# A change to a kernel

A Trainium2 kernel in Tile for eight cores. Each change is traced through the code before it is run; then its result is given, and at the end why.

## The inputs

From the reference program:

~~~python
kernel_name = 'mk_xattn_ffn_d1_seqx_r2_b9cb98'
~~~

The reference program's inputs, by name, type and shape, before any split over the cores:

~~~text
x: bfloat16 [16, 512, 512]
ctx_1024: bfloat16 [16, 120, 512]
L0_xattn_Wq: bfloat16 [512, 512]
L0_xattn_Wk: bfloat16 [512, 512]
L0_xattn_Wv: bfloat16 [512, 512]
L0_xattn_Wo: bfloat16 [512, 512]
L0_ffn_w_gate: bfloat16 [1536, 512]
L0_ffn_w_up: bfloat16 [1536, 512]
L0_ffn_w_down: bfloat16 [512, 1536]
~~~

## The kernel

This version passes the check below.

~~~python
import numpy as np
from concourse import mybir, bass
from concourse.libnrt import PhysicalAddress, logical_to_physical_core_id, get_dma_mask_from_physical
A = mybir.AluOpType
AF = mybir.ActivationFunctionType
AX = mybir.AxisListType
ET = mybir.EngineType
BF = mybir.dt.bfloat16
F32 = mybir.dt.float32
I16 = mybir.dt.int16
U16 = mybir.dt.uint16
G8 = [list(range(8))]
MESH = ("core_a", "core_b", "hbm")
QMAX = 32767.0
MAGIC = 12582912.0
SHIFT = 2.0 ** -33
def input_shard_spec():
    return {
        "x": (MESH, None, None),
        "ctx_1024": (MESH, None, None),
        "L0_ffn_w_gate": (MESH, None),
        "L0_ffn_w_up": (MESH, None),
        "L0_ffn_w_down": (MESH, None),
    }
def _consts():
    ident = np.eye(128, dtype=np.float32)
    J = np.zeros((128, 128), np.float32)
    for i in range(64):
        J[2 * i, 2 * i + 1] = -1.0
        J[2 * i + 1, 2 * i] = 1.0
    sel = np.zeros((128, 2, 32), np.float32)
    bsel = np.zeros((128, 2, 128), np.float32)
    for g in range(2):
        sel[:120, g, g] = SHIFT
        sel[:120, g, 2:] = SHIFT
        for r in range(4):
            bsel[32 * r + g, g, 32 * r:32 * r + 32] = 1.0
    inv = 10000.0 ** (-np.arange(0, 32, 2, dtype=np.float64) / 32)
    ang = np.arange(512)[None, :] * inv[(np.arange(128) % 32) // 2][:, None]
    parts = [ident, J.T, J, sel.reshape(128, -1), bsel.reshape(128, -1), np.cos(ang), np.sin(ang)]
    return np.concatenate(parts, 1).astype(mybir.dt.np(BF))
def kernel(tc, ins, outs):
    nc = tc.nc
    V, S, P, T = nc.vector, nc.scalar, nc.gpsimd, nc.tensor
    out = outs[0][:, :, :].flatten_outer_dims()
    with tc.sbuf_pool(name="mem", bufs=1) as mem, tc.sbuf_pool(name="small", bufs=1) as sm:
        _body(tc, nc, V, S, P, T, ins, out, mem, sm)
def _body(tc, nc, V, S, P, T, ins, out, mem, sm):
    uid = [0]
    def st(cols, dt=F32):
        uid[0] += 1
        return sm.tile([128, cols], dt, name="sc%d" % uid[0])
    def at(kb, shape, dt, name, bufs=1):
        return mem.tile(shape, dt, name=name, offset=int(kb * 1024), bufs=bufs)
    CW = 128 * 3 + 64 + 256 + 1024
    cst = at(0, [128, CW], BF, "cst")
    ident, JT, J = cst[:, 0:128], cst[:, 128:256], cst[:, 256:384]
    sel = cst[:, 384:448].rearrange("p (g c) -> p g c", g=2)
    bsel = cst[:, 448:704].rearrange("p (g c) -> p g c", g=2)
    cosT, sinT = cst[:, 704:1216], cst[:, 1216:1728]
    identf = sm.tile([128, 128], F32, name="identf")
    onesf = sm.tile([128, 128], F32, name="onesf")
    eps = sm.tile([128, 1], F32, name="eps")
    V.memset(eps[:], 1e-5)
    V.memset(onesf[:], 1.0)
    x1 = at(4, [128, 8, 512], BF, "x1")
    WgT = at(12, [128, 4, 1536], BF, "WgT")
    WuT = at(24, [128, 4, 1536], BF, "WuT")
    WdT = at(36, [128, 8, 12, 64], BF, "WdT")
    hT = at(48, [128, 4, 1024], BF, "hT")
    hmax = at(154, [128, 2, 512], BF, "hmax")
    def exchange(vals, nv, ppool, ptag):
        uid[0] += 1
        e = sm.tile([128, 8, nv], F32, name="ex%d" % uid[0])
        with tc.collective(replica_groups=G8, shared_outs=[e[:]], sems=1) as cc:
            (r,) = cc.sems
            inc = cc.remote_dma_broadcast_einops(e[:], vals[:], remote_sem=r, repeat="R p f -> S p R f")
            cc.wait_inc(r, inc, acquire=[e[:]])
        m = st(nv)
        V.tensor_reduce(out=m[:], in_=e[:].rearrange("p r f -> p f r"), axis=AX.X, op=A.max)
        d = sm.tile([128, nv, 128], F32, name="exd%d" % uid[0])
        for j in range(nv):
            V.tensor_scalar(out=d[:, j, :], in0=identf[:], scalar1=m[:, j:j + 1], scalar2=None, op0=A.mult)
        pt = ppool.tile([128, 2, 512], F32, name="pex", tag=ptag)
        for j in range(nv):
            T.matmul(pt[:, 0, 128 * j:128 * j + 128], lhsT=onesf[:], rhs=d[:, j, :], start=True, stop=True)
        res = st(nv)
        V.tensor_reduce(out=res[:], in_=pt[:, 0, 0:128 * nv].rearrange("p (f n) -> p f n", f=nv), axis=AX.X, op=A.max)
        return res
    def ts(out_, in_, s1, op0, s2=None, op1=None):
        if op1 is None:
            V.tensor_scalar(out=out_, in0=in_, scalar1=s1, scalar2=None, op0=op0)
        else:
            V.tensor_scalar(out=out_, in0=in_, scalar1=s1, scalar2=s2, op0=op0, op1=op1)
    with tc.psum_pool(name="psa", bufs=3) as psa, tc.psum_pool(name="pso", bufs=1) as pso, \
            tc.manual_schedule(engines={ET.PE, ET.Activation, ET.DVE, ET.Pool, ET.SP}):
        S.preload_act_table_set("natural_log_exp_and_others")
        tab = nc.inline_tensor(_consts(), name="cst_table")
        xt = at(56, [128, 8, 512], BF, "xt")
        xl = ins["x"][:, :, :].flatten_outer_dims().rearrange("(t p) d -> p t d", p=128)
        cx = at(96, [128, 2, 512], BF, "cx")
        Wt = {n: at(kb, [128, 4, 512], BF, n) for n, kb in (("Wq", 80), ("Wk", 84), ("Wv", 88), ("Wo", 92))}
        wg = at(168, [128, 2, 512], BF, "wg")
        wu = at(170, [128, 2, 512], BF, "wu")
        wd = at(172, [128, 768], BF, "wd")
        def load_x(i):
            nc.sync.dma_start(out=xt[:, 2 * i:2 * i + 2, :], in_=xl[:, 2 * i:2 * i + 2, :])
        def load_w(n):
            nc.sync.dma_start(out=Wt[n][:], in_=ins["L0_xattn_" + n][:, :].rearrange("(k p) e -> p k e", p=128))
        load_x(0)
        nc.sync.dma_start(out=cst[:, 0:128], in_=tab[:, 0:128])
        load_x(1)
        nc.sync.dma_start(out=cx[0:120], in_=ins["ctx_1024"][:, :, :].rearrange("b s d -> s b d"))
        load_w("Wk")
        load_w("Wq")
        nc.sync.dma_start(out=cst[:, 128:CW], in_=tab[:, 128:CW])
        load_x(2)
        load_x(3)
        load_w("Wv")
        nc.sync.dma_start(out=wg[0:96], in_=ins["L0_ffn_w_gate"][:, :].rearrange("(a p) d -> p a d", p=96))
        nc.sync.dma_start(out=wu[0:96], in_=ins["L0_ffn_w_up"][:, :].rearrange("(a p) d -> p a d", p=96))
        for i in range(2):
            nc.sync.dma_start(out=wd[64 * i:64 * i + 64, :], in_=ins["L0_ffn_w_down"][:, 768 * i:768 * i + 768])
        load_w("Wo")
        def psA():
            return psa.tile([128, 2, 512], F32, name="pA", tag="a")
        warm_in = at(148, [128, 512], BF, "warm_in")
        V.memset(warm_in[:], 0.0)
        def warm(p_, n):
            for _ in range(n):
                T.matmul(p_, lhsT=warm_in[:, 0:128], rhs=warm_in[:, 0:p_.shape[1]], start=True, stop=True)
        def stats(srcs):
            uid[0] += 1
            bs = sm.tile([128, 2, 6], F32, name="bs%d" % uid[0])
            mv = sm.tile([128, 2, 2], F32, name="mv%d" % uid[0])
            for j in range(2):
                V.bn_stats(out=bs[:, j, :], in_=srcs[j])
            for j in range(2):
                V.bn_aggr(out=mv[:, j, :], in_=bs[:, j, :])
            nm, ln, rs = st(2), st(2), st(2)
            ts(nm[:], mv[:, :, 0], -1.0, A.mult)
            S.activation(out=ln[:], in_=mv[:, :, 1], func=AF.Ln, bias=eps[:, 0:1])
            S.activation(out=rs[:], in_=ln[:], func=AF.Exp, scale=-0.5)
            return nm, rs
        def apply(src, dst, i, co):
            for j in range(2):
                ts(dst[:, 2 * i + j, :], src[:, 2 * i + j, :], co[0][:, j:j + 1], A.add, co[1][:, j:j + 1], A.mult)
        def transpose_pair(src, i, dst, eng):
            pt = psa.tile([128, 2, 4, 128], BF, name="ptr", tag="a")
            for j in range(2):
                for k in range(4):
                    T.transpose(pt[:, j, k, :], src[:, 2 * i + j, 128 * k:128 * k + 128], ident)
            o_ = dst[:, :, 256 * i:256 * i + 256].rearrange("p k (j c) -> p j k c", j=2)
            if eng is S:
                S.activation(out=o_, in_=pt[:], func=AF.Copy)
            else:
                V.tensor_copy(out=o_, in_=pt[:])
        def xtile(i):
            return [xt[:, 2 * i + j, :] for j in range(2)]
        xn = at(64, [128, 8, 512], BF, "xn")
        xnT = at(72, [128, 4, 1024], BF, "xnT")
        cT = at(98, [128, 4, 2, 120], BF, "cT")
        kraw = at(54, [128, 4, 2, 120], BF, "kraw")
        k1 = at(100, [128, 4, 2, 120], BF, "k1")
        k2 = at(102, [128, 4, 2, 120], BF, "k2")
        krj = at(104, [128, 2, 4, 2, 120], BF, "krj")
        Vt = at(108, [128, 2, 512], BF, "Vt")
        t1 = [[at(110 + 4 * b + 2 * m, [128, 2, 512], BF, "t1_%d%d" % (b, m)) for m in range(2)] for b in range(2)]
        t2 = [[at(118 + 4 * b + 2 * m, [128, 2, 512], BF, "t2_%d%d" % (b, m)) for m in range(2)] for b in range(2)]
        def k_pair(mp):
            pk = psA()
            for j in range(2):
                for k in range(4):
                    T.matmul(pk[:, j, 0:240], lhsT=Wt["Wk"][:, k, 128 * (2 * mp + j):128 * (2 * mp + j) + 128], rhs=cT[:, k, :, :], start=k == 0, stop=k == 3)
            S.activation(out=kraw[:, 2 * mp:2 * mp + 2, :, :], in_=pk[:, :, 0:240].rearrange("p j (b c) -> p j b c", b=2), func=AF.Copy)
        def k_rope(mp):
            for tb, dst in ((cosT, k1), (sinT, k2)):
                V.tensor_tensor(out=dst[:, 2 * mp:2 * mp + 2, :, :].rearrange("p m b c -> p (m b) c"), in0=kraw[:, 2 * mp:2 * mp + 2, :, :].rearrange("p m b c -> p (m b) c"), in1=tb[:, None, 0:120].broadcast_to([128, 4, 120]), op=A.mult)
        def k_merge(m):
            pk = psA()
            T.matmul(pk[:, 0, 0:240], lhsT=ident, rhs=k1[:, m, :, :], start=True, stop=False)
            T.matmul(pk[:, 0, 0:240], lhsT=JT, rhs=k2[:, m, :, :], start=False, stop=True)
            T.matmul(pk[:, 1, 0:240], lhsT=J, rhs=k1[:, m, :, :], start=True, stop=False)
            T.matmul(pk[:, 1, 0:240], lhsT=ident, rhs=k2[:, m, :, :], start=False, stop=True)
            S.activation(out=krj[:, :, m, :, :].rearrange("p a b c -> p a (b c)"), in_=pk[:, :, 0:240], func=AF.Copy)
        def q_pair(b, mp, pq=None):
            qb = at(126 + 4 * b + 2 * mp, [128, 2, 512], BF, "qb_%d%d" % (b, mp))
            pq = pq or psA()
            for j in range(2):
                m = 2 * mp + j
                for k in range(4):
                    T.matmul(pq[:, j, :], lhsT=Wt["Wq"][:, k, 128 * m:128 * m + 128], rhs=xnT[:, k, 512 * b:512 * b + 512], start=k == 0, stop=k == 3)
            S.activation(out=qb[:], in_=pq[:], func=AF.Copy)
            return qb
        def q_rope(b, mp, qb):
            V.tensor_tensor(out=t1[b][mp][:], in0=qb[:], in1=cosT[:, None, :].broadcast_to([128, 2, 512]), op=A.mult)
            V.tensor_tensor(out=t2[b][mp][:], in0=qb[:], in1=sinT[:, None, :].broadcast_to([128, 2, 512]), op=A.mult)
        wv_, qs_ = {}, {}
        def quant_scale(w, np_, nblk, n):
            wv = w[0:np_].rearrange("p a d -> p (a d)") if len(w.shape) == 3 else w[0:np_]
            wv_[n] = wv.rearrange("p (n c) -> p n c", c=32)
            am = sm.tile([128, nblk], F32, name=n + "am")
            V.tensor_reduce(out=am[0:np_], in_=wv_[n], axis=AX.X, op=A.max, apply_absolute_value=True)
            ts(am[0:np_], am[0:np_], 1.0 / 7.0, A.mult, 1e-12, A.max)
            ri = sm.tile([128, nblk], F32, name=n + "ri")
            V.reciprocal(out=ri[0:np_], in_=am[0:np_])
            qs_[n] = am, ri
        def quant_rows(np_, nblk, n):
            am, ri = qs_[n]
            q = at({"g": 48, "u": 50, "d": 52}[n], [128, nblk, 32], I16, "wq" + n)
            P.tensor_tensor(out=q[0:np_], in0=wv_[n], in1=ri[0:np_, :, None].broadcast_to([np_, nblk, 32]), op=A.mult)
            r = at({"g": 174, "u": 176, "d": 178}[n], [128, nblk, 32], BF, "wr" + n)
            P.tensor_tensor(out=r[0:np_], in0=q[0:np_], in1=am[0:np_, :, None].broadcast_to([np_, nblk, 32]), op=A.mult)
            return r
        def gather(dst, src, pat):
            with tc.collective(replica_groups=G8, shared_outs=[dst], sems=1) as cc:
                (r,) = cc.sems
                inc = cc.remote_dma_broadcast_einops(dst, src, remote_sem=r, repeat=pat)
                cc.wait_inc(r, inc, acquire=[dst])
        def gather_gu(r, dst, n):
            r = r[:].rearrange("p n c -> p (n c)").rearrange("p (a d) -> p a d", a=2)
            pt = psa.tile([128, 4, 256], BF, name="pwt", tag="a")
            for a in range(2):
                for k in range(4):
                    T.transpose(pt[:, k, 96 * a:96 * a + 96], r[0:96, a, 128 * k:128 * k + 128], ident[0:96, 0:96])
            wT = at({"g": 181.5, "u": 183}[n], [128, 4, 192], BF, "wT" + n)
            V.tensor_copy(out=wT[:], in_=pt[:, :, 0:192])
            gather(dst[:], wT[:], "R p k c -> S p k (R c)")
        def gather_d(r):
            r = r[:].rearrange("p n c -> p (n c)")
            pt = psa.tile([128, 6, 2, 64], BF, name="pwt", tag="a")
            for i in range(6):
                T.transpose(pt[:, i, :, :], r[:, 128 * i:128 * i + 128], ident)
            wT = at(180, [128, 12, 64], BF, "wTd")
            V.tensor_copy(out=wT[:].rearrange("p (h i) c -> p i h c", h=2), in_=pt[:])
            gather(WdT[:], wT[:], "R p i c -> S p R i c")
        attnT = at(72, [128, 4, 1024], BF, "attnT")
        scs, es, Obs, Dps = {}, {}, {}, {}
        def scores(b, g):
            sc = [psA() for _ in range(2)]
            for kk, tt, first in ((0, t1, True), (1, t2, False)):
                for r in range(4):
                    T.matmul(sc[r // 2][0:120, r % 2, :], lhsT=krj[32 * r:32 * r + 32, kk, g, b, :], rhs=tt[b][g // 2][32 * r:32 * r + 32, g % 2, :], start=first, stop=not first, tile_position=(32 * r, 0))
            scs[b, g] = sc
        def expo(b, g):
            es[b, g] = []
            for j in range(2):
                e = at(156, [128, 2, 512], BF, "e", 6)
                S.activation(out=e[0:120], in_=scs[b, g][j][0:120], func=AF.Exp, scale=32.0 ** -0.5)
                es[b, g].append(e)
        def pv_(b, g, eng):
            if g % 2 == 0:
                Dps[b, g // 2] = pso.tile([128, 512], F32, name="Dp")
            Dp = Dps[b, g // 2]
            Op = pso.tile([128, 512], F32, name="Op")
            for r in range(4):
                h = 4 * g + r
                T.matmul(Op[32 * r:32 * r + 32, :], lhsT=Vt[0:120, b, 32 * h:32 * h + 32], rhs=es[b, g][r // 2][0:120, r % 2, :], start=True, stop=True, tile_position=(0, 32 * r))
            for r in range(4):
                T.matmul(Dp[32 * r:32 * r + 32, :], lhsT=sel[0:120, g % 2, :], rhs=es[b, g][r // 2][0:120, r % 2, :], start=g % 2 == 0, stop=g % 2 == 1, tile_position=(0, 32 * r))
            Obs[b, g] = at(134 + 4 * b + g, [128, 512], BF, "Ob%d_%d" % (b, g))
            if eng is S:
                S.activation(out=Obs[b, g][:], in_=Op[:], func=AF.Copy)
            else:
                V.tensor_copy(out=Obs[b, g][:], in_=Op[:])
        def recip(b, gp):
            l = at(142, [128, 512], F32, "rD", 2)
            S.activation(out=l[:], in_=Dps[b, gp][:], func=AF.Ln)
            rb = at(146, [128, 512], BF, "rDb", 2)
            S.activation(out=rb[:], in_=l[:], func=AF.Exp, scale=-1.0)
            return rb
        def normalise(b, gp, rb):
            pr = psA()
            for j in range(2):
                T.matmul(pr[:, j, :], lhsT=bsel[:, j, :], rhs=rb[:], start=True, stop=True)
            for j in range(2):
                V.tensor_tensor(out=attnT[:, 2 * gp + j, 512 * b:512 * b + 512], in0=pr[:, j, :], in1=Obs[b, 2 * gp + j][:], op=A.mult)
        h_ = at(64, [128, 8, 512], BF, "h_")
        def project(po, i, ks):
            for j in range(2):
                for k in ks:
                    T.matmul(po[:, j, :], lhsT=attnT[:, k, 128 * (2 * i + j):128 * (2 * i + j) + 128], rhs=Wt["Wo"][:, k, :], start=k == 0, stop=False)
                if ks[-1] == 3:
                    T.matmul(po[:, j, :], lhsT=ident, rhs=xt[:, 2 * i + j, :], start=False, stop=True)
        def residual(po, i):
            S.activation(out=x1[:, 2 * i:2 * i + 2, :], in_=po[:], func=AF.Copy)
            return stats([po[:, j, :] for j in range(2)])
        def absmax(i):
            if i == 0:
                ts(hmax[:].bitcast(U16), h_[:, 0:2, :].bitcast(U16), 0x7fff, A.bitwise_and)
                return
            ab = at(150, [128, 2, 512], BF, "ab", 2)
            ts(ab[:].bitcast(U16), h_[:, 2 * i:2 * i + 2, :].bitcast(U16), 0x7fff, A.bitwise_and)
            V.tensor_tensor(out=hmax[:], in0=hmax[:], in1=ab[:], op=A.max)
        pw = psA()
        warm(pw[:, 0, :], 7)
        co = {0: stats(xtile(0))}
        pt = psa.tile([128, 4, 256], BF, name="pct", tag="a")
        for b in range(2):
            for k in range(4):
                T.transpose(pt[:, k, 128 * b:128 * b + 120], cx[0:120, b, 128 * k:128 * k + 128], ident[0:120, 0:120])
        V.tensor_copy(out=identf[:], in_=ident)
        co[1] = stats(xtile(1))
        apply(xt, xn, 0, co[0])
        V.tensor_copy(out=cT[:], in_=pt[:].rearrange("p k (b c) -> p k b c", b=2)[:, :, :, 0:120])
        transpose_pair(xn, 0, xnT, S)
        apply(xt, xn, 1, co[1])
        k_pair(0)
        transpose_pair(xn, 1, xnT, V)
        k_pair(1)
        qb0 = q_pair(0, 0)
        k_rope(0)
        k_rope(1)
        q_rope(0, 0, qb0)
        for m in range(4):
            k_merge(m)
            if m == 1:
                co[2] = stats(xtile(2))
        scores(0, 0)
        pv = psA()
        for b in range(2):
            for k in range(4):
                T.matmul(pv[0:120, b, :], lhsT=cT[:, k, b, :], rhs=Wt["Wv"][:, k, :], start=k == 0, stop=k == 3)
        expo(0, 0)
        S.activation(out=Vt[0:120], in_=pv[0:120], func=AF.Copy, scale=SHIFT)
        qb1 = q_pair(0, 1)
        apply(xt, xn, 2, co[2])
        co[3] = stats(xtile(3))
        q_rope(0, 1, qb1)
        apply(xt, xn, 3, co[3])
        scores(0, 1)
        expo(0, 1)
        transpose_pair(xn, 2, xnT, V)
        transpose_pair(xn, 3, xnT, V)
        pv_(0, 0, V)
        quant_scale(wg, 96, 32, "g")
        quant_scale(wu, 96, 32, "u")
        quant_scale(wd, 128, 24, "d")
        rg = quant_rows(96, 32, "g")
        ru = quant_rows(96, 32, "u")
        rd = quant_rows(128, 24, "d")
        scores(0, 2)
        expo(0, 2)
        qb0 = q_pair(1, 0)
        pv_(0, 1, V)
        q_rope(1, 0, qb0)
        scores(0, 3)
        rb = recip(0, 0)
        expo(0, 3)
        qb1 = q_pair(1, 1)
        pv_(0, 2, V)
        q_rope(1, 1, qb1)
        normalise(0, 0, rb)
        scores(1, 0)
        expo(1, 0)
        gather_gu(rg, WgT, "g")
        pv_(0, 3, V)
        scores(1, 1)
        rb = recip(0, 1)
        expo(1, 1)
        gather_gu(ru, WuT, "u")
        pv_(1, 0, V)
        normalise(0, 1, rb)
        scores(1, 2)
        po = psA()
        project(po, 0, [0, 1, 2, 3])
        expo(1, 2)
        co[0] = residual(po, 0)
        pv_(1, 1, V)
        scores(1, 3)
        rb = recip(1, 0)
        expo(1, 3)
        apply(x1, h_, 0, co[0])
        po = psA()
        project(po, 1, [0, 1, 2, 3])
        pv_(1, 2, V)
        co[1] = residual(po, 1)
        normalise(1, 0, rb)
        apply(x1, h_, 1, co[1])
        absmax(0)
        pv_(1, 3, V)
        rb = recip(1, 1)
        transpose_pair(h_, 0, hT, S)
        po2 = psA()
        project(po2, 2, [0, 1])
        normalise(1, 1, rb)
        project(po2, 2, [2, 3])
        co[2] = residual(po2, 2)
        po3 = psA()
        project(po3, 3, [0, 1, 2, 3])
        transpose_pair(h_, 1, hT, S)
        absmax(1)
        co[3] = residual(po3, 3)
        apply(x1, h_, 2, co[2])
        transpose_pair(h_, 2, hT, S)
        apply(x1, h_, 3, co[3])
        absmax(2)
        transpose_pair(h_, 3, hT, S)
        absmax(3)
        V.tensor_tensor(out=hmax[:, 0, :], in0=hmax[:, 0, :], in1=hmax[:, 1, :], op=A.max)
        hm = st(1)
        V.tensor_reduce(out=hm[:], in_=hmax[:, 0, :], axis=AX.X, op=A.max)
        gather_d(rd)
    with tc.psum_pool(name="psf", bufs=4) as psf:
        M = exchange(hm, 1, psf, "f")
        sh, ish = st(1), st(1)
        ts(sh[:], M[:], 1.0 / QMAX, A.mult, 1e-12, A.max)
        V.reciprocal(out=ish[:], in_=sh[:])
        hq = [at(104 + 4 * i, [128, 4, 512], BF, "hq%d" % i) for i in range(2)]
        for i in range(2):
            for k in range(0, 4, 2):
                src = hT[:, k:k + 2, 512 * i:512 * i + 512]
                ts(src.bitcast(I16), src, ish[:, 0:1], A.mult)
                V.tensor_copy(out=hq[i][:, k:k + 2, :], in_=src.bitcast(I16))
        def proj(WT, it):
            p_ = psf.tile([128, 2, 512], F32, name="pf_", tag="f")
            for half in range(2):
                for k in range(4):
                    T.matmul(p_[:, half, :], lhsT=WT[:, k, 128 * it:128 * it + 128], rhs=hq[half][:, k, :], start=k == 0, stop=k == 3)
            return p_
        def fold(acc, src, op, first):
            if first:
                V.tensor_copy(out=acc[:], in_=src)
            else:
                V.tensor_tensor(out=acc[:], in0=acc[:], in1=src, op=op)
        Gt = [at(56 + 2 * i, [128, 1024], BF, "G%d" % i) for i in range(12)]
        gmx, gmn, smn = [at(112 + 2 * i, [128, 1024], BF, n) for i, n in enumerate(("gmx", "gmn", "smn"))]
        for it in range(12):
            p_ = proj(WgT, it)
            pv_ = p_[:].rearrange("p a c -> p (a c)")
            S.activation(out=Gt[it][:], in_=pv_, func=AF.Copy)
            si = at(122, [128, 1024], BF, "sit", 3)
            S.activation(out=si[:], in_=pv_, func=AF.Silu, scale=sh[:, 0:1])
            fold(gmx, Gt[it][:], A.max, it == 0)
            fold(gmn, Gt[it][:], A.min, it == 0)
            fold(smn, si[:], A.min, it == 0)
        gv = st(3)
        V.tensor_reduce(out=gv[:, 0:1], in_=gmx[:], axis=AX.X, op=A.max)
        V.tensor_reduce(out=gv[:, 1:2], in_=gmn[:], axis=AX.X, op=A.min, negate=True)
        V.tensor_reduce(out=gv[:, 2:3], in_=smn[:], axis=AX.X, op=A.min, negate=True)
        GM = exchange(gv, 3, psf, "f")
        mg, sg, isg, c1 = st(1), st(1), st(1), st(1)
        V.tensor_tensor(out=mg[:], in0=GM[:, 0:1], in1=GM[:, 1:2], op=A.max)
        V.tensor_tensor(out=mg[:], in0=mg[:], in1=sh[:], op=A.mult)
        ts(sg[:], mg[:], 1.0 / QMAX, A.mult, 1e-12, A.max)
        V.reciprocal(out=isg[:], in_=sg[:])
        V.tensor_tensor(out=c1[:], in0=isg[:], in1=sh[:], op=A.mult)
        mb, mi, ms, mu, mp = st(1, BF), st(1, I16), st(1, BF), st(1, U16), st(1, BF)
        V.tensor_copy(out=mb[:], in_=GM[:, 0:1])
        ts(mi[:], mb[:], c1[:, 0:1], A.mult)
        S.activation(out=ms[:], in_=mi[:], func=AF.Sigmoid, scale=sg[:, 0:1])
        ts(mu[:], ms[:], 65536.0, A.mult)
        V.tensor_tensor(out=mp[:], in0=mi[:], in1=mu[:], op=A.mult)
        m2, t65, s2, is2, c2 = st(1), st(1), st(1), st(1), st(1)
        ts(t65[:], sg[:], 1.0 / 65536.0, A.mult)
        V.scalar_tensor_tensor(out=m2[:], in0=mp[:], scalar=t65[:, 0:1], in1=GM[:, 2:3], op0=A.mult, op1=A.max)
        ts(s2[:], m2[:], 1.0 / QMAX, A.mult, 1e-12, A.max)
        V.reciprocal(out=is2[:], in_=s2[:])
        V.tensor_tensor(out=c2[:], in0=is2[:], in1=t65[:], op=A.mult)
        Ut = [at(80 + 2 * i, [128, 1024], BF, "U%d" % i) for i in range(12)]
        umx = at(118, [128, 1024], BF, "umx")
        for it in range(12):
            p_ = proj(WuT, it)
            S.activation(out=Ut[it][:], in_=p_[:].rearrange("p a c -> p (a c)"), func=AF.Copy)
            ab = at(128, [128, 1024], BF, "abt", 3)
            ts(ab[:].bitcast(U16), Ut[it][:].bitcast(U16), 0x7fff, A.bitwise_and)
            fold(umx, ab[:], A.max, it == 0)
        for it in range(12):
            gi = Gt[it][:].bitcast(I16)
            P.tensor_scalar(out=gi, in0=Gt[it][:], scalar1=c1[:, 0:1], scalar2=1.0, op0=A.mult, op1=A.mult)
            sg_ = at(134, [128, 1024], BF, "sg_t", 3)
            S.activation(out=sg_[:], in_=gi, func=AF.Sigmoid, scale=sg[:, 0:1])
            sq = at(140, [128, 1024], U16, "sqt", 3)
            ts(sq[:], sg_[:], 65536.0, A.mult)
            pr = at(146, [128, 1024], BF, "prt", 3)
            V.tensor_tensor(out=pr[:], in0=gi, in1=sq[:], op=A.mult)
            ts(gi, pr[:], c2[:, 0:1], A.mult)
        um = st(1)
        V.tensor_reduce(out=um[:], in_=umx[:], axis=AX.X, op=A.max)
        UM = exchange(um, 1, psf, "f")
        su, isu, cu = st(1), st(1), st(1)
        V.tensor_tensor(out=su[:], in0=UM[:], in1=sh[:], op=A.mult)
        ts(su[:], su[:], 1.0 / QMAX, A.mult, 1e-12, A.max)
        V.reciprocal(out=isu[:], in_=su[:])
        V.tensor_tensor(out=cu[:], in0=isu[:], in1=sh[:], op=A.mult)
        omx = at(120, [128, 1024], BF, "omx")
        for it in range(12):
            ui = Ut[it][:].bitcast(I16)
            if it % 2:
                P.tensor_scalar(out=ui, in0=Ut[it][:], scalar1=cu[:, 0:1], scalar2=1.0, op0=A.mult, op1=A.mult)
            else:
                S.activation(out=ui, in_=Ut[it][:], func=AF.Copy, scale=cu[:, 0:1])
            V.tensor_tensor(out=Ut[it][:], in0=Gt[it][:].bitcast(I16), in1=ui, op=A.mult)
            ab = at(128, [128, 1024], BF, "abt", 3)
            ts(ab[:].bitcast(U16), Ut[it][:].bitcast(U16), 0x7fff, A.bitwise_and)
            fold(omx, ab[:], A.max, it == 0)
        om = st(1)
        V.tensor_reduce(out=om[:], in_=omx[:], axis=AX.X, op=A.max)
        OM = exchange(om, 1, psf, "f")
        s2u, so, iso, co = st(1), st(1), st(1), st(1)
        V.tensor_tensor(out=s2u[:], in0=s2[:], in1=su[:], op=A.mult)
        V.tensor_tensor(out=so[:], in0=OM[:], in1=s2u[:], op=A.mult)
        ts(so[:], so[:], 1.0 / QMAX, A.mult, 1e-12, A.max)
        V.reciprocal(out=iso[:], in_=so[:])
        V.tensor_tensor(out=co[:], in0=iso[:], in1=s2u[:], op=A.mult)
        for it in range(12):
            ts(Gt[it][:].bitcast(I16), Ut[it][:], co[:, 0:1], A.mult)
            V.tensor_copy(out=Ut[it][:], in_=Gt[it][:].bitcast(I16))
        yt = [at(152 + t, [128, 512], BF, "y%d" % t) for t in range(8)]
        every = [at(kb, [128, 8, 512], BF, "ev%d" % t) for t, kb in enumerate((12, 20, 28, 48, 104, 160, 168, 176))]
        orow = out.rearrange("(r t p) d -> p r t d", r=8, p=128)
        for t in range(8):
            pd = psf.tile([128, 2, 512], F32, name="pd", tag="f")
            for it in range(12):
                T.matmul(pd[:, 0, :].rearrange("p (r c) -> p r c", r=8), lhsT=Ut[it][:, 128 * t:128 * t + 128], rhs=WdT[:, :, it, :], start=it == 0, stop=it == 11)
            V.scalar_tensor_tensor(out=yt[t][:], in0=pd[:, 0, :], scalar=so[:, 0:1], in1=x1[:, t, :], op0=A.mult, op1=A.add)
        def mask(a, b):
            return get_dma_mask_from_physical(a, b)
        def phys(lg, arm):
            return logical_to_physical_core_id(lg, arm.node_id_4, trn_type="TRN2")
        with tc.collective(replica_groups=G8, shared_outs=[e[:] for e in every], sems=8) as cc:
            for arm in tc.SwitchCoreId([ET.Pool, ET.SP], n=256):
                me = arm.logical % 8
                first = arm.logical - me
                pd_ = phys(first, arm)
                pa_ = PhysicalAddress.from_phys(pd_)
                if me:
                    for t in range(8):
                        cc.remote_dma(every[t][:, me, :], yt[t][:], remote_sem=cc.sems[t], pid=pa_.pnc, routing_id=pa_.rid, dma_engine_mask=mask(arm.pa.phys, pd_))
                else:
                    cc.wait_entry_barrier(synchronizes=[e[:] for e in every])
                    tot = sum(bin(mask(phys(first + k, arm), pd_)).count("1") for k in range(1, 8))
                    for t in range(8):
                        nc.sync.dma_start(out=orow[:, 0, t, :], in_=yt[t][:])
                        cc.wait_inc(cc.sems[t], tot, acquire=[every[t][:]])
                        nc.sync.dma_start(out=orow[:, 1:8, t, :], in_=every[t][:, 1:8, :])
~~~

## The check

Each version is built for the chip and then run in the instruction-level simulator with its race detector on. The run must end, and the outputs must be finite and agree with the reference within bounds. A version can fail by a data race, a semaphore race, a deadlock, NaN or inf, wrong values, a read of memory that it has not written, or a refusal by the build. The simulator fills memory that was never written with NaN and refuses most reads of bytes that still belong to an earlier tile. Tile gives a tile its slot at its first write; tiles of one tag take their slots in the order in which the code first writes them, while other ready work may be reordered; a deadlock over slots is found when the kernel is built.

## Change 1, to the kernel above

~~~diff
--- before.py
+++ after.py
@@ -92,8 +92,8 @@
             V.tensor_scalar(out=out_, in0=in_, scalar1=s1, scalar2=None, op0=op0)
         else:
             V.tensor_scalar(out=out_, in0=in_, scalar1=s1, scalar2=s2, op0=op0, op1=op1)
-    with tc.psum_pool(name="psa", bufs=3) as psa, tc.psum_pool(name="pso", bufs=1) as pso, \
-            tc.manual_schedule(engines={ET.PE, ET.Activation, ET.DVE, ET.Pool, ET.SP}):
+    with tc.psum_pool(name="psa", bufs=2) as psa, tc.psum_pool(name="pso", bufs=1) as pso, \
+            tc.manual_schedule(engines={ET.SP}):
         S.preload_act_table_set("natural_log_exp_and_others")
         tab = nc.inline_tensor(_consts(), name="cst_table")
         xt = at(56, [128, 8, 512], BF, "xt")
@@ -124,6 +124,8 @@
         load_w("Wo")
         def psA():
             return psa.tile([128, 2, 512], F32, name="pA", tag="a")
+        def psW(shape, dt=F32):
+            return psa.tile(shape, dt, name="pW", tag="w")
         warm_in = at(148, [128, 512], BF, "warm_in")
         V.memset(warm_in[:], 0.0)
         def warm(p_, n):
@@ -142,15 +144,18 @@
             S.activation(out=ln[:], in_=mv[:, :, 1], func=AF.Ln, bias=eps[:, 0:1])
             S.activation(out=rs[:], in_=ln[:], func=AF.Exp, scale=-0.5)
             return nm, rs
+        def apply_pool(src, dst, i, co):
+            for j in range(2):
+                P.tensor_scalar(out=dst[:, 2 * i + j, :], in0=src[:, 2 * i + j, :], scalar1=co[0][:, j:j + 1], scalar2=co[1][:, j:j + 1], op0=A.add, op1=A.mult)
         def apply(src, dst, i, co):
             for j in range(2):
                 ts(dst[:, 2 * i + j, :], src[:, 2 * i + j, :], co[0][:, j:j + 1], A.add, co[1][:, j:j + 1], A.mult)
         def transpose_pair(src, i, dst, eng):
-            pt = psa.tile([128, 2, 4, 128], BF, name="ptr", tag="a")
+            pt = psW([128, 2, 4, 128], BF)
             for j in range(2):
                 for k in range(4):
                     T.transpose(pt[:, j, k, :], src[:, 2 * i + j, 128 * k:128 * k + 128], ident)
-            o_ = dst[:, :, 256 * i:256 * i + 256].rearrange("p k (j c) -> p j k c", j=2)
+            o_ = dst.rearrange("p k (j c) -> p j k c", j=2)
             if eng is S:
                 S.activation(out=o_, in_=pt[:], func=AF.Copy)
             else:
@@ -158,43 +163,42 @@
         def xtile(i):
             return [xt[:, 2 * i + j, :] for j in range(2)]
         xn = at(64, [128, 8, 512], BF, "xn")
-        xnT = at(72, [128, 4, 1024], BF, "xnT")
+        xnT = [at(72 + 4 * b, [128, 4, 512], BF, "xnT%d" % b) for b in range(2)]
         cT = at(98, [128, 4, 2, 120], BF, "cT")
         kraw = at(54, [128, 4, 2, 120], BF, "kraw")
         k1 = at(100, [128, 4, 2, 120], BF, "k1")
         k2 = at(102, [128, 4, 2, 120], BF, "k2")
         krj = at(104, [128, 2, 4, 2, 120], BF, "krj")
         Vt = at(108, [128, 2, 512], BF, "Vt")
-        t1 = [[at(110 + 4 * b + 2 * m, [128, 2, 512], BF, "t1_%d%d" % (b, m)) for m in range(2)] for b in range(2)]
-        t2 = [[at(118 + 4 * b + 2 * m, [128, 2, 512], BF, "t2_%d%d" % (b, m)) for m in range(2)] for b in range(2)]
+        t1 = [[at(110 + 4 * b + m, [128, 512], BF, "t1_%d%d" % (b, m)) for m in range(4)] for b in range(2)]
+        t2 = [[at(118 + 4 * b + m, [128, 512], BF, "t2_%d%d" % (b, m)) for m in range(4)] for b in range(2)]
         def k_pair(mp):
-            pk = psA()
+            pk = psW([128, 2, 2, 120])
             for j in range(2):
                 for k in range(4):
-                    T.matmul(pk[:, j, 0:240], lhsT=Wt["Wk"][:, k, 128 * (2 * mp + j):128 * (2 * mp + j) + 128], rhs=cT[:, k, :, :], start=k == 0, stop=k == 3)
-            S.activation(out=kraw[:, 2 * mp:2 * mp + 2, :, :], in_=pk[:, :, 0:240].rearrange("p j (b c) -> p j b c", b=2), func=AF.Copy)
+                    T.matmul(pk[:, j, :, :], lhsT=Wt["Wk"][:, k, 128 * (2 * mp + j):128 * (2 * mp + j) + 128], rhs=cT[:, k, :, :], start=k == 0, stop=k == 3)
+            S.activation(out=kraw[:, 2 * mp:2 * mp + 2, :, :], in_=pk[:], func=AF.Copy)
         def k_rope(mp):
             for tb, dst in ((cosT, k1), (sinT, k2)):
                 V.tensor_tensor(out=dst[:, 2 * mp:2 * mp + 2, :, :].rearrange("p m b c -> p (m b) c"), in0=kraw[:, 2 * mp:2 * mp + 2, :, :].rearrange("p m b c -> p (m b) c"), in1=tb[:, None, 0:120].broadcast_to([128, 4, 120]), op=A.mult)
         def k_merge(m):
-            pk = psA()
-            T.matmul(pk[:, 0, 0:240], lhsT=ident, rhs=k1[:, m, :, :], start=True, stop=False)
-            T.matmul(pk[:, 0, 0:240], lhsT=JT, rhs=k2[:, m, :, :], start=False, stop=True)
-            T.matmul(pk[:, 1, 0:240], lhsT=J, rhs=k1[:, m, :, :], start=True, stop=False)
-            T.matmul(pk[:, 1, 0:240], lhsT=ident, rhs=k2[:, m, :, :], start=False, stop=True)
-            S.activation(out=krj[:, :, m, :, :].rearrange("p a b c -> p a (b c)"), in_=pk[:, :, 0:240], func=AF.Copy)
-        def q_pair(b, mp, pq=None):
-            qb = at(126 + 4 * b + 2 * mp, [128, 2, 512], BF, "qb_%d%d" % (b, mp))
-            pq = pq or psA()
-            for j in range(2):
-                m = 2 * mp + j
-                for k in range(4):
-                    T.matmul(pq[:, j, :], lhsT=Wt["Wq"][:, k, 128 * m:128 * m + 128], rhs=xnT[:, k, 512 * b:512 * b + 512], start=k == 0, stop=k == 3)
-            S.activation(out=qb[:], in_=pq[:], func=AF.Copy)
-            return qb
-        def q_rope(b, mp, qb):
-            V.tensor_tensor(out=t1[b][mp][:], in0=qb[:], in1=cosT[:, None, :].broadcast_to([128, 2, 512]), op=A.mult)
-            V.tensor_tensor(out=t2[b][mp][:], in0=qb[:], in1=sinT[:, None, :].broadcast_to([128, 2, 512]), op=A.mult)
+            pk = psW([128, 2, 2, 120])
+            T.matmul(pk[:, 0, :, :], lhsT=ident, rhs=k1[:, m, :, :], start=True, stop=False)
+            T.matmul(pk[:, 0, :, :], lhsT=JT, rhs=k2[:, m, :, :], start=False, stop=True)
+            T.matmul(pk[:, 1, :, :], lhsT=J, rhs=k1[:, m, :, :], start=True, stop=False)
+            T.matmul(pk[:, 1, :, :], lhsT=ident, rhs=k2[:, m, :, :], start=False, stop=True)
+            S.activation(out=krj[:, :, m, :, :], in_=pk[:], func=AF.Copy)
+        def q_proj(b, m, eng):
+            qb = at(126 + 4 * b + m, [128, 512], BF, "qb_%d%d" % (b, m))
+            pq = psW([128, 512])
+            for k in range(4):
+                T.matmul(pq[:], lhsT=Wt["Wq"][:, k, 128 * m:128 * m + 128], rhs=xnT[b][:, k, :], start=k == 0, stop=k == 3)
+            if eng is S:
+                S.activation(out=qb[:], in_=pq[:], func=AF.Copy)
+            else:
+                V.tensor_copy(out=qb[:], in_=pq[:])
+            V.tensor_tensor(out=t1[b][m][:], in0=qb[:], in1=cosT, op=A.mult)
+            V.tensor_tensor(out=t2[b][m][:], in0=qb[:], in1=sinT, op=A.mult)
         wv_, qs_ = {}, {}
         def quant_scale(w, np_, nblk, n):
             wv = w[0:np_].rearrange("p a d -> p (a d)") if len(w.shape) == 3 else w[0:np_]
@@ -219,7 +223,7 @@
                 cc.wait_inc(r, inc, acquire=[dst])
         def gather_gu(r, dst, n):
             r = r[:].rearrange("p n c -> p (n c)").rearrange("p (a d) -> p a d", a=2)
-            pt = psa.tile([128, 4, 256], BF, name="pwt", tag="a")
+            pt = psW([128, 4, 256], BF)
             for a in range(2):
                 for k in range(4):
                     T.transpose(pt[:, k, 96 * a:96 * a + 96], r[0:96, a, 128 * k:128 * k + 128], ident[0:96, 0:96])
@@ -228,19 +232,19 @@
             gather(dst[:], wT[:], "R p k c -> S p k (R c)")
         def gather_d(r):
             r = r[:].rearrange("p n c -> p (n c)")
-            pt = psa.tile([128, 6, 2, 64], BF, name="pwt", tag="a")
+            pt = psW([128, 6, 2, 64], BF)
             for i in range(6):
                 T.transpose(pt[:, i, :, :], r[:, 128 * i:128 * i + 128], ident)
             wT = at(180, [128, 12, 64], BF, "wTd")
             V.tensor_copy(out=wT[:].rearrange("p (h i) c -> p i h c", h=2), in_=pt[:])
             gather(WdT[:], wT[:], "R p i c -> S p R i c")
-        attnT = at(72, [128, 4, 1024], BF, "attnT")
+        attnT = [at(72 + 4 * b, [128, 4, 512], BF, "attnT%d" % b) for b in range(2)]
         scs, es, Obs, Dps = {}, {}, {}, {}
         def scores(b, g):
             sc = [psA() for _ in range(2)]
             for kk, tt, first in ((0, t1, True), (1, t2, False)):
                 for r in range(4):
-                    T.matmul(sc[r // 2][0:120, r % 2, :], lhsT=krj[32 * r:32 * r + 32, kk, g, b, :], rhs=tt[b][g // 2][32 * r:32 * r + 32, g % 2, :], start=first, stop=not first, tile_position=(32 * r, 0))
+                    T.matmul(sc[r // 2][0:120, r % 2, :], lhsT=krj[32 * r:32 * r + 32, kk, g, b, :], rhs=tt[b][g][32 * r:32 * r + 32, :], start=first, stop=not first, tile_position=(32 * r, 0))
             scs[b, g] = sc
         def expo(b, g):
             es[b, g] = []
@@ -270,21 +274,23 @@
             S.activation(out=rb[:], in_=l[:], func=AF.Exp, scale=-1.0)
             return rb
         def normalise(b, gp, rb):
-            pr = psA()
-            for j in range(2):
-                T.matmul(pr[:, j, :], lhsT=bsel[:, j, :], rhs=rb[:], start=True, stop=True)
-            for j in range(2):
-                V.tensor_tensor(out=attnT[:, 2 * gp + j, 512 * b:512 * b + 512], in0=pr[:, j, :], in1=Obs[b, 2 * gp + j][:], op=A.mult)
+            for j in range(2):
+                pr = psW([128, 512])
+                T.matmul(pr[:], lhsT=bsel[:, j, :], rhs=rb[:], start=True, stop=True)
+                V.tensor_tensor(out=attnT[b][:, 2 * gp + j, :], in0=pr[:], in1=Obs[b, 2 * gp + j][:], op=A.mult)
         h_ = at(64, [128, 8, 512], BF, "h_")
-        def project(po, i, ks):
-            for j in range(2):
-                for k in ks:
-                    T.matmul(po[:, j, :], lhsT=attnT[:, k, 128 * (2 * i + j):128 * (2 * i + j) + 128], rhs=Wt["Wo"][:, k, :], start=k == 0, stop=False)
-                if ks[-1] == 3:
-                    T.matmul(po[:, j, :], lhsT=ident, rhs=xt[:, 2 * i + j, :], start=False, stop=True)
-        def residual(po, i):
-            S.activation(out=x1[:, 2 * i:2 * i + 2, :], in_=po[:], func=AF.Copy)
-            return stats([po[:, j, :] for j in range(2)])
+        def project(i, add):
+            for t in (2 * i, 2 * i + 1):
+                po = psW([128, 512])
+                if not add:
+                    T.matmul(po[:], lhsT=ident, rhs=xt[:, t, :], start=True, stop=False)
+                for k in range(4):
+                    T.matmul(po[:], lhsT=attnT[t // 4][:, k, 128 * (t % 4):128 * (t % 4) + 128], rhs=Wt["Wo"][:, k, :], start=add and k == 0, stop=k == 3)
+                if add:
+                    V.tensor_tensor(out=x1[:, t, :], in0=po[:], in1=xt[:, t, :], op=A.add)
+                else:
+                    S.activation(out=x1[:, t, :], in_=po[:], func=AF.Copy)
+            return stats([x1[:, t, :] for t in (2 * i, 2 * i + 1)])
         def absmax(i):
             if i == 0:
                 ts(hmax[:].bitcast(U16), h_[:, 0:2, :].bitcast(U16), 0x7fff, A.bitwise_and)
@@ -292,10 +298,10 @@
             ab = at(150, [128, 2, 512], BF, "ab", 2)
             ts(ab[:].bitcast(U16), h_[:, 2 * i:2 * i + 2, :].bitcast(U16), 0x7fff, A.bitwise_and)
             V.tensor_tensor(out=hmax[:], in0=hmax[:], in1=ab[:], op=A.max)
-        pw = psA()
-        warm(pw[:, 0, :], 7)
+        pw = psW([128, 512])
+        warm(pw[:], 7)
         co = {0: stats(xtile(0))}
-        pt = psa.tile([128, 4, 256], BF, name="pct", tag="a")
+        pt = psW([128, 4, 256], BF)
         for b in range(2):
             for k in range(4):
                 T.transpose(pt[:, k, 128 * b:128 * b + 120], cx[0:120, b, 128 * k:128 * k + 128], ident[0:120, 0:120])
@@ -303,104 +309,94 @@
         co[1] = stats(xtile(1))
         apply(xt, xn, 0, co[0])
         V.tensor_copy(out=cT[:], in_=pt[:].rearrange("p k (b c) -> p k b c", b=2)[:, :, :, 0:120])
-        transpose_pair(xn, 0, xnT, S)
+        transpose_pair(xn, 0, xnT[0][:, :, 0:256], S)
         apply(xt, xn, 1, co[1])
+        transpose_pair(xn, 1, xnT[0][:, :, 256:512], V)
         k_pair(0)
-        transpose_pair(xn, 1, xnT, V)
         k_pair(1)
-        qb0 = q_pair(0, 0)
         k_rope(0)
         k_rope(1)
-        q_rope(0, 0, qb0)
+        q_proj(0, 0, S)
         for m in range(4):
             k_merge(m)
-            if m == 1:
-                co[2] = stats(xtile(2))
         scores(0, 0)
-        pv = psA()
+        q_proj(0, 1, S)
+        expo(0, 0)
+        co[2] = stats(xtile(2))
         for b in range(2):
+            pv = psW([128, 512])
             for k in range(4):
-                T.matmul(pv[0:120, b, :], lhsT=cT[:, k, b, :], rhs=Wt["Wv"][:, k, :], start=k == 0, stop=k == 3)
-        expo(0, 0)
-        S.activation(out=Vt[0:120], in_=pv[0:120], func=AF.Copy, scale=SHIFT)
-        qb1 = q_pair(0, 1)
-        apply(xt, xn, 2, co[2])
-        co[3] = stats(xtile(3))
-        q_rope(0, 1, qb1)
-        apply(xt, xn, 3, co[3])
+                T.matmul(pv[0:120, :], lhsT=cT[:, k, b, :], rhs=Wt["Wv"][:, k, :], start=k == 0, stop=k == 3)
+            S.activation(out=Vt[0:120, b, :], in_=pv[0:120, :], func=AF.Copy, scale=SHIFT)
         scores(0, 1)
         expo(0, 1)
-        transpose_pair(xn, 2, xnT, V)
-        transpose_pair(xn, 3, xnT, V)
+        q_proj(0, 2, S)
+        apply_pool(xt, xn, 2, co[2])
+        co[3] = stats(xtile(3))
         pv_(0, 0, V)
-        quant_scale(wg, 96, 32, "g")
-        quant_scale(wu, 96, 32, "u")
-        quant_scale(wd, 128, 24, "d")
-        rg = quant_rows(96, 32, "g")
-        ru = quant_rows(96, 32, "u")
-        rd = quant_rows(128, 24, "d")
         scores(0, 2)
         expo(0, 2)
-        qb0 = q_pair(1, 0)
-        pv_(0, 1, V)
-        q_rope(1, 0, qb0)
+        q_proj(0, 3, S)
+        apply_pool(xt, xn, 3, co[3])
+        transpose_pair(xn, 2, xnT[1][:, :, 0:256], V)
+        transpose_pair(xn, 3, xnT[1][:, :, 256:512], V)
+        pv_(0, 1, S)
         scores(0, 3)
         rb = recip(0, 0)
         expo(0, 3)
-        qb1 = q_pair(1, 1)
+        q_proj(1, 0, S)
+        quant_scale(wg, 96, 32, "g")
+        rg = quant_rows(96, 32, "g")
         pv_(0, 2, V)
-        q_rope(1, 1, qb1)
-        normalise(0, 0, rb)
         scores(1, 0)
         expo(1, 0)
+        normalise(0, 0, rb)
+        q_proj(1, 1, S)
+        quant_scale(wu, 96, 32, "u")
+        ru = quant_rows(96, 32, "u")
+        pv_(0, 3, S)
         gather_gu(rg, WgT, "g")
-        pv_(0, 3, V)
         scores(1, 1)
         rb = recip(0, 1)
         expo(1, 1)
+        q_proj(1, 2, S)
+        normalise(0, 1, rb)
+        quant_scale(wd, 128, 24, "d")
+        rd = quant_rows(128, 24, "d")
         gather_gu(ru, WuT, "u")
         pv_(1, 0, V)
-        normalise(0, 1, rb)
         scores(1, 2)
-        po = psA()
-        project(po, 0, [0, 1, 2, 3])
         expo(1, 2)
-        co[0] = residual(po, 0)
-        pv_(1, 1, V)
+        q_proj(1, 3, S)
+        co[0] = project(0, True)
+        pv_(1, 1, S)
         scores(1, 3)
         rb = recip(1, 0)
         expo(1, 3)
-        apply(x1, h_, 0, co[0])
-        po = psA()
-        project(po, 1, [0, 1, 2, 3])
+        gather_d(rd)
+        apply_pool(x1, h_, 0, co[0])
+        normalise(1, 0, rb)
+        co[1] = project(1, True)
         pv_(1, 2, V)
-        co[1] = residual(po, 1)
-        normalise(1, 0, rb)
-        apply(x1, h_, 1, co[1])
-        absmax(0)
+        apply_pool(x1, h_, 1, co[1])
         pv_(1, 3, V)
         rb = recip(1, 1)
-        transpose_pair(h_, 0, hT, S)
-        po2 = psA()
-        project(po2, 2, [0, 1])
+        absmax(0)
+        transpose_pair(h_, 0, hT[:, :, 0:256], S)
+        transpose_pair(h_, 1, hT[:, :, 256:512], S)
         normalise(1, 1, rb)
-        project(po2, 2, [2, 3])
-        co[2] = residual(po2, 2)
-        po3 = psA()
-        project(po3, 3, [0, 1, 2, 3])
-        transpose_pair(h_, 1, hT, S)
+        co[2] = project(2, False)
         absmax(1)
-        co[3] = residual(po3, 3)
         apply(x1, h_, 2, co[2])
-        transpose_pair(h_, 2, hT, S)
+        co[3] = project(3, False)
+        transpose_pair(h_, 2, hT[:, :, 512:768], S)
+        absmax(2)
         apply(x1, h_, 3, co[3])
-        absmax(2)
-        transpose_pair(h_, 3, hT, S)
+        transpose_pair(h_, 3, hT[:, :, 768:1024], S)
         absmax(3)
         V.tensor_tensor(out=hmax[:, 0, :], in0=hmax[:, 0, :], in1=hmax[:, 1, :], op=A.max)
         hm = st(1)
         V.tensor_reduce(out=hm[:], in_=hmax[:, 0, :], axis=AX.X, op=A.max)
-        gather_d(rd)
     with tc.psum_pool(name="psf", bufs=4) as psf:
         M = exchange(hm, 1, psf, "f")
         sh, ish = st(1), st(1)
~~~

### Trace

1. Hunks in order.
   - `psa` goes from 3 buffers to 2; `manual_schedule` now names only `ET.SP`.
   - `psW` adds PSUM tag "w".
   - `apply_pool` is new, on GpSimd; `transpose_pair` takes a "w" tile and a sliced `dst`.
   - `xnT` and `attnT` split into two 4 KiB halves at 72 and 76. `t1`, `t2`, `qb` split into 1 KiB tiles.
   - `k_pair` and `k_merge` pack both `j` into one `[128, 2, 2, 120]` tile; `q_proj` replaces `q_pair` and `q_rope`.
   - The gathers' transposes use "w".
   - `normalise` and `project` use one-bank tiles; `project` takes `add`, and the statistics read `x1`.
   - The main sequence is reordered; `gather_d` moves earlier.

2. PSUM space. Tag "a" now holds only `[128, 2, 512]` F32, 4096 bytes, two banks, times 2: four banks. Tag "w" maximum: `[128,512]` F32 is 2048 bytes, `[128,2,4,128]` BF is 2048, `[128,2,2,120]` F32 is 1920, so one bank times 2. `Dp` and `Op` take one each. The total is 4+2+2 = 8 banks, exactly full.

3. SBUF offsets. `t1` runs 110 to 118, `t2` 118 to 126, `qb` 126 to 134, `Obs` 134 to 142, the same ranges as before. `xnT1` ends at 80, where `Wq` begins. No new bytes collide.

4. Can tag "a" starve with two slots? `scores(0,0)` takes both. `expo(0,0)` reads both, and precedes `scores(0,1)` in the code. Middle: `scores(1,0)`, `expo(1,0)`, then `scores(1,1)`. Last: `scores(1,3)` follows `expo(1,2)`. Every pair is drained before the next is first written, so two slots suffice.

5. Can tag "w" starve? Each "w" tile is filled and drained inside its own helper, or nearly so: `pw` has no reader, and the context tile is drained by `V.tensor_copy(out=cT[:]...)` before `transpose_pair(xn, 0, ...)`. In `project(2, False)` the matmul `lhsT=ident, rhs=xt[:, t, :], start=True` has its inputs early. Could it seize a slot that `normalise(1, 1, rb)` needs? First writes of one tag follow code order, so both `pr` tiles precede `po`; the later matmuls of `po` need only those and earlier ones. No cycle forms.

6. `Dp` has one buffer. The tile of (0,0) is started in `pv_(0, 0, V)`, finished in `pv_(0, 1, S)`, and read by `recip(0, 0)`, all before `pv_(0, 2, V)`. `recip(0,1)` precedes `pv_(1,0)`, and `recip(1,0)` precedes `pv_(1,2)`. "e" has six slots; at most two groups, four tiles, are live in code order.

7. Packed accumulation groups in `k_merge`. Columns 0 to 239 and 240 to 479 share one bank. The Trainium skill's PSUM page says that a starting matmul clears the written-bits of the whole bank over its quadrants. In code order the `pk[:, 0]` group ends before `pk[:, 1]` starts, and its data stays, so the numbers hold. With PE no longer manual, could `J` times `k1` move ahead of `JT` times `k2`, as `k2` is written after `k1`? That would make the second matmul overwrite. But Tile tracks dependencies by bank within a tensor, and same-bank TensorE pairs keep their queue order. That order is sufficient here because matmuls start and complete in program order. `k_pair` is protected likewise: `j = 0, k = 3` stops before `j = 1, k = 0` starts.

8. Offset reuse with free scheduling. `attnT[0]` overlays `xnT[0]`. Its first write is in `normalise(0, 0, rb)`, whose "w" tile comes after that of `q_proj(0, 3, S)`, the last reader. `attnT[1]` is first written in `normalise(1, 0, rb)`, after `q_proj(1, 3, S)`. The semaphores and slot release cover completion. `h_` over `xn` is reached only through `x1`, which needs all of batch 0's attention; `xn`'s pairs 2 and 3 are read by transposes whose "w" tiles come earlier still.

9. `hT` at 48 to 56 overlays `wqg`, `wqu`, `wqd` and `kraw`. Could `hT` be written before `wqd`? The `hT` write reads a "w" tile coded after `gather_d(rd)`'s tile, and that tile is filled from `rd`, which is computed from `wqd`. So the order is forced. The last reader of `kraw` is `k_rope(1)`, long before.

10. Producer before reader. `scores(0,g)` reads `t1[0][g]`: `q_proj(0,1)`, `(0,2)` and `(0,3)` each precede their `scores`. For batch 1, `transpose_pair(xn, 2...)` and `(xn, 3...)` precede `q_proj(1, 0, S)`, and `q_proj(1, g)` precedes `scores(1, g)`. Both halves of `Vt` precede `pv_(0, 0, V)`. `project(0, True)` reads `attnT[0]` chunks 0 to 3, filled by `normalise(0,0)` and `(0,1)`. For t = 4, `attnT[1]` is complete after `normalise(1, 1, rb)`. Each `rb` is consumed before the name is reassigned.

11. `project` flags. With `add` true, k = 0 starts, k = 3 stops, and VectorE adds `xt`. With `add` false, the identity matmul starts, k = 0 to 3 accumulate. Each path adds the residual exactly once. The addition has one PSUM input and one SBUF input, which is legal.

12. Operands. `apply_pool` reads `xt` or `x1`, and SBUF scalars; GpSimd touches no PSUM, and the kernel already uses this `tensor_scalar` form with pointer scalars. `dst.rearrange` on 256 columns yields `[128, 2, 4, 128]`, equal to `pt`. `krj[:, :, m, :, :]` is `[128, 2, 2, 120]`, equal to `pk`.

13. Values. Statistics now come from bf16 `x1` rather than fp32 PSUM. Those are the numbers that are then normalised, so the shift is of rounding size. The written regions read from each PSUM tile match: 120 of each 128 context columns, 192 of 256 in the gate and up transposes.

14. Collectives. The three gathers keep their own `sems=1`, destinations and waits. `gather_d` reads `rd` after `quant_rows(128, 24, "d")`. All cores run the same code in these gathers. The internals of the collective helper are not printed; the later exchanges already run outside any manual schedule.

15. Weighing: no fault was found. The riskiest access is the packed bank in `k_merge` under a free scheduler, closed by bank-level ordering within `pk` and the stop before the next start. The PSUM budget is full but fits. The forecast is that this version should pass, with residual doubt on scheduling of slots.

Verdict before the run: it passes the check (chance of passing: 79 in 100).

### Result

The version passed the check.

## Why change 1 passed

A near version deadlocked:

~~~text
concourse.bass_interp.DeadlockException: Deadlock detected!
Tile pW_518 (needed by I-519, InstMatmult from kernel.py::192) is waiting for a slot of tag 'w' of pool 'psa' (bufs=2); all of that tag's slots are held by pW_511, pW_514.
Tile attnT_171 (needed by I-513, InstTensorTensor from kernel.py::277) is waiting for a slot of tag 'offset=73728 bytes=8192 bufs=1 align_bytes=32' of pool 'mem' (bufs=1); all of that tag's slots are held by xnT_148.
If the tiles on a line above must be live at the same time, raise bufs= for their tag or give some of them another tag.
[cut]
~~~

From that version to this one (the hunks that bear on the fault; 7 others are left out):

~~~diff
--- before.py
+++ after.py
@@ -161,5 +164,5 @@
             return [xt[:, 2 * i + j, :] for j in range(2)]
         xn = at(64, [128, 8, 512], BF, "xn")
-        xnT = at(72, [128, 4, 1024], BF, "xnT")
+        xnT = [at(72 + 4 * b, [128, 4, 512], BF, "xnT%d" % b) for b in range(2)]
         cT = at(98, [128, 4, 2, 120], BF, "cT")
         kraw = at(54, [128, 4, 2, 120], BF, "kraw")
@@ -190,5 +193,5 @@
             pq = psW([128, 512])
             for k in range(4):
-                T.matmul(pq[:], lhsT=Wt["Wq"][:, k, 128 * m:128 * m + 128], rhs=xnT[:, k, 512 * b:512 * b + 512], start=k == 0, stop=k == 3)
+                T.matmul(pq[:], lhsT=Wt["Wq"][:, k, 128 * m:128 * m + 128], rhs=xnT[b][:, k, :], start=k == 0, stop=k == 3)
             if eng is S:
                 S.activation(out=qb[:], in_=pq[:], func=AF.Copy)
@@ -236,5 +239,5 @@
             V.tensor_copy(out=wT[:].rearrange("p (h i) c -> p i h c", h=2), in_=pt[:])
             gather(WdT[:], wT[:], "R p i c -> S p R i c")
-        attnT = at(72, [128, 4, 1024], BF, "attnT")
+        attnT = [at(72 + 4 * b, [128, 4, 512], BF, "attnT%d" % b) for b in range(2)]
         scs, es, Obs, Dps = {}, {}, {}, {}
         def scores(b, g):
@@ -275,5 +278,5 @@
                 pr = psW([128, 512])
                 T.matmul(pr[:], lhsT=bsel[:, j, :], rhs=rb[:], start=True, stop=True)
-                V.tensor_tensor(out=attnT[:, 2 * gp + j, 512 * b:512 * b + 512], in0=pr[:], in1=Obs[b, 2 * gp + j][:], op=A.mult)
+                V.tensor_tensor(out=attnT[b][:, 2 * gp + j, :], in0=pr[:], in1=Obs[b, 2 * gp + j][:], op=A.mult)
         h_ = at(64, [128, 8, 512], BF, "h_")
         def project(i, add):
@@ -283,5 +286,5 @@
                     T.matmul(po[:], lhsT=ident, rhs=xt[:, t, :], start=True, stop=False)
                 for k in range(4):
-                    T.matmul(po[:], lhsT=attnT[:, k, 128 * t:128 * t + 128], rhs=Wt["Wo"][:, k, :], start=add and k == 0, stop=k == 3)
+                    T.matmul(po[:], lhsT=attnT[t // 4][:, k, 128 * (t % 4):128 * (t % 4) + 128], rhs=Wt["Wo"][:, k, :], start=add and k == 0, stop=k == 3)
                 if add:
                     V.tensor_tensor(out=x1[:, t, :], in0=po[:], in1=xt[:, t, :], op=A.add)
@@ -307,7 +310,7 @@
         apply(xt, xn, 0, co[0])
         V.tensor_copy(out=cT[:], in_=pt[:].rearrange("p k (b c) -> p k b c", b=2)[:, :, :, 0:120])
-        transpose_pair(xn, 0, xnT, S)
+        transpose_pair(xn, 0, xnT[0][:, :, 0:256], S)
         apply(xt, xn, 1, co[1])
-        transpose_pair(xn, 1, xnT, V)
+        transpose_pair(xn, 1, xnT[0][:, :, 256:512], V)
         k_pair(0)
         k_pair(1)
~~~

The easiest place to break is the reuse of offset 72 by `attnT` while `q_proj` still reads `xnT`. In the near version both were single 8192-byte tiles with `bufs=1`, so the first write, in `normalise(0, 0, rb)`, needed all of `xnT` released. Yet a `q_proj` coded later still read it, through a "w" tile that comes after the `pr` tiles.

The message shows the ring: `attnT_171` waits for `xnT_148`; `pW_511` and `pW_514` hold both "w" slots, and `pW_518` waits for one. By the hunk headers, line 192 is the matmul of `q_proj` that reads `xnT`, so `pW_518` is a later projection's, and line 277 is the TensorTensor of `normalise` that drains a `pr` tile. The numbers fit: `pW_511` and `pW_514` stand on either side of the stalled I-513, as the two `pr` tiles of one `normalise` would.

Here the line `xnT = [at(72 + 4 * b, [128, 4, 512], BF, "xnT%d" % b) for b in range(2)]` and its `attnT` twin cut the ring. `attnT[0]` waits only for `xnT[0]`, last read by `q_proj(0, 3, S)`, before `normalise(0, 0, rb)`. `attnT[1]` is first written in `normalise(1, 0, rb)`, after `q_proj(1, 3, S)`. The rule, from the check's text and the message: a tile gets its slot at first write, so the old holder's last reader must not queue behind that write.

On a chip. No chip run of this version is shown, and a pass in the simulator leaves that open.

The trace in hindsight. The forecast was right, and step 8 decided it: it placed the last reader of each `xnT` half before the first write of the matching `attnT` half. It did not say that whole tiles would have deadlocked.

Step 5's "No cycle forms" holds only together with step 8, because a "w" slot can be held by a `pr` tile whose drain waits on offset 72; step 5 tested `project(2, False)` and not that path. The result settles the slot doubts left in step 15.

Recounted: eight PSUM banks; tiles of 4096, 2048 and 1920 bytes; `xnT[1]` ending at 80; 240 columns per `k_merge` group. Step 12 is loose: the kernel's earlier GpSimd `tensor_scalar` takes one pointer scalar and the constant 1.0, while `apply_pool` takes two pointer scalars, a form that only VectorE's `apply` used before.

To carry over. When a reordered Tile kernel reuses a fixed offset with `bufs=1`, check that every reader of the old tile is coded before the new tile's first write, for the whole tile and not just the slice. Check too whether a later reader needs a PSUM slot held until that write.
